# A change to a kernel

A Trainium2 kernel in raw Bass. Each change is traced through the code before it is run; then its result is given, and at the end why.

## The inputs

From the reference program:

~~~python
kernel_name = 'mk_xattn_ffn_d2_seqx_r8_54e696'
~~~

The reference program's inputs, by name, type and shape:

~~~text
x: float32 [32, 128, 128]
ctx_1024: float32 [32, 128, 128]
L0_xattn_w_q: float32 [128, 128]
L0_xattn_b_q: float32 [128]
L0_xattn_w_k: float32 [128, 128]
L0_xattn_b_k: float32 [128]
L0_xattn_w_v: float32 [128, 128]
L0_xattn_b_v: float32 [128]
L0_xattn_w_o: float32 [128, 128]
L0_xattn_b_o: float32 [128]
L0_ffn_gate_w: float32 [8, 128]
L0_ffn_expert_w: float32 [8, 128, 128]
L1_xattn_Wq: float32 [128, 128]
L1_xattn_bq: float32 [128]
L1_xattn_Wk: float32 [128, 128]
L1_xattn_bk: float32 [128]
L1_xattn_Wv: float32 [128, 128]
L1_xattn_bv: float32 [128]
L1_xattn_Wo: float32 [128, 128]
L1_xattn_bo: float32 [128]
L1_ffn_router_w: float32 [128, 8]
L1_ffn_gate_proj: float32 [8, 128, 352]
L1_ffn_up_proj: float32 [8, 128, 352]
L1_ffn_down_proj: float32 [8, 352, 128]
~~~

## The kernel

This version passes the check below. Parts that the changes do not touch are left out, as marked.

~~~python
from contextlib import ExitStack
import concourse.bass as bass
from concourse import mybir
ALU = mybir.AluOpType
ACT = mybir.ActivationFunctionType
AX_X = mybir.AxisListType.X
F32 = mybir.dt.float32
BF16 = mybir.dt.bfloat16
FP16 = mybir.dt.float16
I32 = mybir.dt.int32
B = 32
T = 128
D = 128
H = 16
DH = D // H
G = 4
NG = B // G
GT = G * T
VW = DH + 1
H2 = H // 2
RUNS = ((0, 0, 3), (3, 0, 2), (5, 0, 1))
K_RUNS = ((0, 0, 3), (3, 1, 2), (5, 2, 1))
PROD = 6 * DH
HALF = 64
AHEAD = 3
QK_BUFS = 3
QK_IN = 16 * 2 * 2 * len(RUNS)
STORED = 16
C4 = 4
NC = H // C4
E = 8
F = 352
FCH = ((0, 128), (128, 128), (256, 96))
SLOTS = 2 * B + E
# ... lines 35 to 40 stand in the diff
    return max(count, 0) if isinstance(count, int) else count
class Group:
    def __init__(self, turn, p):
        self.turn, self.p, self.n = turn, p, turn * 2 + p
    def after(self):
        return Group(self.turn, 1) if self.p == 0 else Group(self.turn + 1, 0)
    def before(self):
        return Group(self.turn, 0) if self.p == 1 else Group(self.turn - 1, 1)
class Seq:
    def __init__(self, g, b):
        self.g, self.b, self.m, self.p, self.turn = g, b, g.n * G + b, b % 2, g.n * (G // 2) + b // 2
    def ahead(self, k):
        if 0 <= self.b + k < G:
            return Seq(self.g, self.b + k)
        return Seq(self.g.after(), self.b + k - G) if k > 0 else Seq(self.g.before(), self.b + k + G)
def all_groups(eng, body, count=NG):
    for n in range(count):
        body(Group(n // 2, n % 2))
def middle_groups(eng, body, count=NG):
    for n in range(1, count - 1):
        body(Group(n // 2, n % 2))
def seq(n):
    return 0 <= n < B
class Batch:
    def __init__(self, i, start, count):
        self.i, self.p, self.start, self.count, self.last = i, i % ROWS, start, count, start + count - 1
        self.halves = count // G
        self.halves_before = start // G
        self.sent_before = 0
    def applies(self, b):
        return self.last + 5 + b // G
    def turns(self, h):
        return self.last + 6 + h
    def scores(self):
        return self.last + 5 + self.halves
    def counts(self):
        return self.scores() + 2
    def moves(self, b):
        return self.counts() + 1 + b
def batches(counts):
    out, start, sent = [], 0, [0] * ROWS
    for i, c in enumerate(counts):
        out.append(Batch(i, start, c))
        out[i].sent_before = sent[i % ROWS]
        sent[i % ROWS] += SENT * c
        start += c
    return out
SENT = 16 * 2
# ... lines 89 to 94 stand in the diff
LAST_TILES = Group(NQ // 2 - 1, 1)
class Stage:
    def __init__(self, sync, tensor, scalar, vector, gpsimd):
        self.sync, self.tensor, self.scalar, self.vector, self.gpsimd = sync, tensor, scalar, vector, gpsimd
def build(nc, a, out):
    ctx = ExitStack()
    in_use = []
    def sem(name):
        in_use.append(nc.alloc_semaphore(name=name))
        return in_use[-1]
    def clear_semaphores():
        nc.clear_and_free_semaphores(in_use)
        nc.all_engine_barrier()
        in_use.clear()
    def scratch(name, shape, dt):
        return nc.dram_tensor(name, shape, dt, kind="Internal").ap()
    with ctx:
        def sb(name, shape, dt=F32, to=ctx):
            return to.enter_context(nc.sbuf_tensor(name, shape, dt))
        banks = ctx.enter_context(nc.psum_tensor("bank", [128, 8 * 512], F32))
# ... lines 115 to 122 stand in the diff
        ident4h = sb("ident4h", [128, 4, HALF], BF16)
        future_h = sb("future_h", [128, 2, 128], BF16)
        earlier_tokens = sb("earlier_tokens", [128, 128], BF16)
        all_tokens = sb("all_tokens", [128, 128], BF16)
        tile_no_i, tile_no = sb("tile_no_i", [128, SLOTS], I32), sb("tile_no", [128, SLOTS])
        wq = [sb(f"wq{l}", [128, D]) for l in range(2)]
        wk = [sb(f"wk{l}", [128, D]) for l in range(2)]
        wv = [sb(f"wv{l}", [128, D]) for l in range(2)]
        wo = [sb(f"wo{l}", [128, D]) for l in range(2)]
        bq = [sb(f"bq{l}", [128, 1]) for l in range(2)]
        bk = [sb(f"bk{l}", [128, 1]) for l in range(2)]
        bv = [sb(f"bv{l}", [128, D]) for l in range(2)]
        bo = [sb(f"bo{l}", [128, D]) for l in range(2)]
        expert0_w = sb("expert0_w", [128, E, D])
        gate0_w = sb("gate0_w", [128, E])
        x_res = sb("x_res", [128, B, D])
        minus_half, minus_one, epsilon = (sb(k, [128, G]) for k in ("minus_half", "minus_one", "epsilon"))
# ... lines 140 to 146 stand in the diff
        weights_in = nc.alloc_semaphore(name="weights_in")
        pick = sb("pick", [128, H2, T], BF16)
        attn = ExitStack()
        qq = [sb(f"qq{p}", [128, H2, GT], BF16, attn) for p in range(QK_BUFS)]
        kk = [sb(f"kk{p}", [128, H2, GT], BF16, attn) for p in range(QK_BUFS)]
        values = [sb(f"values{l}", [128, B, H, VW], to=attn) for l in range(2)]
        early_in = [nc.alloc_semaphore(name=f"early_in{l}") for l in range(2)]
        def load_side(eng, l, g, side, signal):
            tile, src, runs = (qq, q_parts[g], RUNS) if side == "q" else (kk, k_parts[l][g], K_RUNS)
            for slot, part, count in runs:
                by_half = src[part:part + count].rearrange("c d (a i) t -> a (c d) i t", a=2)
                for s in range(2):
                    row = s * HALF + slot * DH
                    eng.dma_start(tile[g % QK_BUFS][row:row + count * DH], by_half[s]).then_inc(signal, 16)
        def store_parts(eng, to, tile, signal):
            eng.dma_start(to.rearrange("c d h t -> (d h) c t"), tile[:]).then_inc(signal, 16)
        def prepare():
            loaded, zeroed = sem("p_loaded"), sem("p_zeroed")
            turned, kept, made, counted = sem("p_turned"), sem("p_kept"), sem("p_made"), sem("p_counted")
            picked, halved = sem("p_picked"), sem("p_halved")
            with ExitStack() as own, nc.Block() as block:
                w_raw = [sb(f"w_raw{i}", [128, D], to=own) for i in range(4)]
                qk_raw = [sb(f"qk_raw{i}", [128, D], to=own) for i in range(2)]
                e_raw = sb("e_raw", [128, E, D], to=own)
                g_raw = sb("g_raw", [E, D], to=own)
                loads = [(w_raw[i][:], a[n]) for i, n in enumerate(
                    ("L0_xattn_w_q", "L0_xattn_w_k", "L0_xattn_w_v", "L0_xattn_w_o"))]
                loads += [(g_raw[:], a["L0_ffn_gate_w"]),
                          (e_raw[:], a["L0_ffn_expert_w"].rearrange("e f h -> f e h")),
                          (qk_raw[0][:], a["L1_xattn_Wq"]), (qk_raw[1][:], a["L1_xattn_Wk"]),
                          (wv[1][:], a["L1_xattn_Wv"]), (wo[1][:], a["L1_xattn_Wo"])]
                for l, pre in enumerate(("L0_xattn_b_", "L1_xattn_b")):
                    loads += [(bq[l][:], a[pre + "q"].rearrange("(h d) -> d h", d=DH)),
                              (bk[l][:], a[pre + "k"].rearrange("(h d) -> d h", d=DH)),
                              (bv[l][:], a[pre + "v"].partition_broadcast(128)),
                              (bo[l][:], a[pre + "o"].partition_broadcast(128))]
                @block.sync
                def _(sp):
                    for to, src in loads:
                        sp.dma_start(to, src, allow_slow_non_contiguous=True).then_inc(loaded, 16)
                    sp.wait_ge(loaded, 16 * len(loads))
                    sp.wait_ge(made, 4)
                    for a in range(2):
                        to = slice(a * HALF, (a + 1) * HALF)
                        for k in range(2):
                            of = slice(k * HALF, (k + 1) * HALF)
                            sp.dma_start(future_h[to, k, :], future[of, :]).then_inc(halved, 16)
                        sp.dma_start(ident4h[to, :, :], ident4[0:HALF, :, 0:HALF]).then_inc(halved, 16)
                    sp.wait_ge(halved, 96)
                @block.gpsimd
                def _(pool):
                    pool.memset(ident[:], 0.0).then_inc(zeroed, 1)
                    pool.memset(ident4[:], 0.0).then_inc(zeroed, 1)
                    pool.memset(future[:], 0.0).then_inc(zeroed, 1)
                    pool.memset(pick[:], 0.0).then_inc(zeroed, 1)
                    pool.memset(earlier_tokens[:], 1.0).then_inc(zeroed, 1)
                    pool.memset(all_tokens[:], 1.0)
                    pool.iota(tile_no_i[:], pattern=[[1, SLOTS]], base=0, channel_multiplier=0).then_inc(counted, 1)
                    pool.memset(minus_half[:], -0.5).then_inc(made, 1)
# ... lines 206 to 219 stand in the diff
                                       pattern=[[0, 4], [-1, 128]], channel_multiplier=1).then_inc(made, 1)
                    pool.affine_select(out=future[:], in_=future[:], compare_op=ALU.is_ge, fill=NEG, base=0,
                                       pattern=[[1, 128]], channel_multiplier=-1).then_inc(made, 1)
                    pool.affine_select(out=earlier_tokens[:], in_=earlier_tokens[:], compare_op=ALU.is_gt, fill=0.0,
                                       base=0, pattern=[[1, 128]], channel_multiplier=-1)
                    for i in range(4):
                        if i:
                            pool.wait_ge(picked, i)
                        pool.affine_select(out=pick[:], in_=pick[:], compare_op=ALU.not_equal, fill=1.0,
                                           base=-(i // 2 * HALF + i % 2 * H2), pattern=[[-1, H2], [0, T]],
                                           channel_multiplier=1).then_inc(picked, 1)
                    for l in range(2):
                        pool.memset(values[l][:, :, :, DH:VW], 1.0)
                @block.tensor
                def _(pe):
                    pe.wait_ge(loaded, 16 * len(loads))
                    pe.wait_ge(made, 4)
                    for i in range(4):
                        pe.transpose(bank[0][:, i * D:(i + 1) * D], w_raw[i][:], ident[:])
                    for e in range(E):
                        pe.transpose(bank[1 + e // 4][:, e % 4 * D:(e % 4 + 1) * D], e_raw[:, e, :], ident[:])
                    pe.transpose(bank[3][:, 0:E], g_raw[:], ident[0:E, 0:E]).then_inc(turned, 1)
                @block.vector
                def _(dve):
                    dve.wait_ge(counted, 1)
                    dve.tensor_copy(tile_no[:], tile_no_i[:])
                    dve.wait_ge(loaded, 16 * len(loads))
                    for i, w in enumerate((wq, wk)):
                        dve.tensor_copy(w[1][:].rearrange("p (d h) -> p d h", d=DH),
                                        qk_raw[i][:].rearrange("p (h d) -> p d h", d=DH))
                    dve.wait_ge(turned, 1)
                    for i, w in enumerate((wq, wk)):
                        dve.tensor_copy(w[0][:].rearrange("p (d h) -> p d h", d=DH),
                                        bank[0][:, i * D:(i + 1) * D].rearrange("p (h d) -> p d h", d=DH))
                    for i, w in enumerate((wv, wo)):
                        dve.tensor_copy(w[0][:], bank[0][:, (i + 2) * D:(i + 3) * D])
                    for c in range(2):
                        dve.tensor_copy(expert0_w[:, 4 * c:4 * c + 4, :], bank[1 + c][:].rearrange("p (e d) -> p e d", e=4))
                    dve.tensor_copy(gate0_w[:], bank[3][:, 0:E]).then_inc(kept, 1)
        def row_stats(dve, g, src, ln):
            for t in range(G):
                last = dve.bn_stats(ln.stats[g.p][:, t, :], src[:, t, :])
            last.then_inc(ln.stats_s, 1)
            dve.wait_ge(ln.stats_s, g.n + 1)
            dve.wait_ge(ln.shift_s, earlier(g.n - 1))
            dve.memset(dve_cell[:], 0.0)
            for t in range(G):
                last = dve.bn_aggr(ln.mv[g.p][:, t, :], ln.stats[g.p][:, t, :])
            last.then_inc(ln.mv_s, 1)
        def row_rstd(pool, g, ln):
            pool.wait_ge(ln.mv_s, g.n + 1)
            pool.tensor_tensor(ln.veps[g.p][:], ln.mv[g.p][:, :, 1], epsilon[:], ALU.add).then_inc(ln.veps_s, 1)
            pool.wait_ge(ln.xn_s, earlier(g.n - 1))
            pool.tensor_tensor(ln.minus[g.p][:], ln.mv[g.p][:, :, 0], minus_one[:], ALU.mult)
            pool.wait_ge(ln.veps_s, g.n + 1)
            pool.tensor_tensor(ln.rstd[g.p][:], ln.veps[g.p][:], minus_half[:], ALU.pow).then_inc(ln.rstd_s, 1)
            pool.wait_ge(ln.rstd_s, g.n + 1)
            pool.tensor_tensor(ln.shift[g.p][:], ln.minus[g.p][:], ln.rstd[g.p][:], ALU.mult).then_inc(ln.shift_s, 1)
        def row_apply(act, g, src, ln):
            act.wait_ge(ln.shift_s, g.n + 1)
            for t in range(G):
                last = act.activation(ln.xn[g.p][:, t, :], src[:, t, :], ACT.Identity, scale=ln.rstd[g.p][:, t:t + 1],
                                      bias=ln.shift[g.p][:, t:t + 1])
            last.then_inc(ln.xn_s, 1)
        class Norm:
            def __init__(self, name, own):
                two = lambda k, shape: [sb(f"{name}_{k}{p}", shape, to=own) for p in range(2)]
                self.stats, self.mv = two("stats", [128, G, 6]), two("mv", [128, G, 2])
                self.veps, self.minus, self.rstd, self.shift = (two(k, [128, G]) for k in ("veps", "minus", "rstd", "shift"))
                self.xn = two("xn", [128, G, D])
                self.stats_s, self.mv_s, self.veps_s, self.rstd_s, self.shift_s, self.xn_s = (
# ... lines 291 to 293 left out
        def project():
# ... lines 295 to 300 left out
            with ExitStack() as own, nc.Block() as block:
                two = lambda k, shape, dt=F32: [sb(f"pj_{k}{p}", shape, dt, own) for p in range(2)]
                ln = Norm("pj_ln", own)
                c_g, c_t, x_t = two("c", [128, G, D]), two("ct", [128, GT]), two("xt", [128, GT])
                parts = [[sb(f"pj_parts{p}{i}", [128, 3, GT], BF16, own) for i in range(3)] for p in range(2)]
                rest = [sb(f"pj_rest{i}", [128, GT], to=own) for i in range(3)]
# ... lines 307 to 313 left out
                def _(sp):
# ... lines 315 to 319 left out
                    def store(g):
                        for i, (_, _, to) in enumerate(items):
                            sp.wait_ge(part2, g.n * 3 + i + 1)
                            store_parts(sp, to[g.n], parts[g.p][i], kq_out[g.p][i])
# ... lines 324 to 408 left out
                def _(dve):
# ... lines 410 to 419 left out
                    def keep_values(g):
                        for l in range(2):
                            dve.wait_ge(v_ps, g.n * 2 + l + 1)
                            dve.tensor_tensor(
                                values[l][:, g.n * G:(g.n + 1) * G, :, 0:DH],
                                v_bank[l][:].rearrange("t (b h d) -> t b h d", b=G, d=DH),
                                bv[l][:].unsqueeze(1).broadcast_to([128, G, D]).rearrange("t b (h d) -> t b h d", d=DH),
# ... lines 427 to 436 left out
                def _(pool):
# ... lines 438 to 442 left out
                    def bias(g):
                        pool.wait_ge(ln.xn_s, g.n + 1)
                        pool.tensor_tensor(x_of(g), x_of(g), bo[0][:].unsqueeze(1).broadcast_to([128, G, D]), ALU.add)
# ... lines 446 to 454 left out
        def attention(l, own):
# ... lines 456 to 464 left out
            PAIRS = NC // 2
            ST = 2 if causal else 3
            END = B + 3
            neg_max = [sb(f"nm{l}{p}", [128, H], to=own) for p in range(2)]
            max_parts = [sb(f"mp{l}{p}", [128, 2, HALF], BF16, own) for p in range(2)]
            max_t = [sb(f"mt{l}{p}", [128, T], BF16, own) for p in range(3)]
            probs_pair = [sb(f"pr{l}{u}", [128, 2 * C4 * T], to=own) for u in range(PAIRS)]
            probs = [probs_pair[c // 2][:, c % 2 * C4 * T:(c % 2 + 1) * C4 * T] for c in range(NC)]
            o_t = [sb(f"ot{l}{p}", [128, C4 * T], to=own) for p in range(2)]
            rec = [sb(f"rc{l}{p}", [128, H], to=own) for p in range(2)]
            o_n = [sb(f"on{l}{p}", [128, D], to=own) for p in range(2)]
            o_nt = [sb(f"ont{l}{p}", [128, T], to=own) for p in range(2)]
# ... lines 477 to 479 left out
            if causal:
# ... lines 481 to 487 left out
                new = lambda name, shape, dt=F32: sb(f"rr{name}", shape, dt, own)
                row = [new(f"row{p}", [128, 2, BMAX, ROW]) for p in range(ROWS)]
# ... lines 490 to 497 left out
                place, place_i = new("place", [128, 2, BMAX]), [new(f"pli{p}", [128, 2, BMAX], I32) for p in range(ROWS)]
                free, base = new("free", [128, E]), new("base", [128, E])
                count, tiles, first, value = (new(k, [128, E]) for k in ("count", "tiles", "first", "value"))
# ... lines 501 to 521 left out
            def on_tensor(pe):
                def hide(pair, of):
                    for turn in range(2):
                        for a in range(2):
                            to = pair[a].rearrange("p (j c) -> p j c", c=T)
                            pe.matmul(to[:, :, half(turn, HALF)], of[half(a, HALF), turn, :], ident4h[half(a, HALF), :, :],
# ... lines 528 to 550 left out
                def scores_t(n, u):
# ... lines 552 to 556 left out
                    to = [st_bank[(k + a) % ST] for a in range(2)]
                    for j in range(C4):
                        for a in range(2):
                            pe.matmul(to[a][:, j * T:(j + 1) * T], kk[buf][half(a, PROD), u * C4 + j, t],
                                      qq[buf][half(a, PROD), u * C4 + j, t], start=True, stop=False, skip_group_check=True)
                        for a in range(2):
                            mm = pe.matmul(to[a][:, j * T:(j + 1) * T], pick[half(a, HALF), u * C4 + j, :],
                                           max_t[n % 3][half(a, HALF), :], start=False, stop=True, skip_group_check=True)
                    mm.then_inc(st_ps, 1)
                def mix(n, c):
# ... lines 567 to 574 left out
                    for j in range(C4):
                        mm = pe.matmul(o_bank[32 * j:32 * j + VW, c * T:(c + 1) * T],
                                       values[l][:, n, c % 2 * H2 + c // 2 * C4 + j, :], probs[c][:, j * T:(j + 1) * T],
                                       start=True, stop=True)
                    mm.then_inc(pv_s, 1)
                def turn_output(n):
                    pe.wait_ge(ot_s, n + 1)
                    pe.wait_ge(norm_s, n)
                    for c in range(NC):
                        to = c % 2 * PAIRS + c // 2
                        mm = pe.transpose(ot_bank[:, to * T:(to + 1) * T], o_t[n % 2][:, c * T:(c + 1) * T], ident[:])
# ... lines 586 to 607 left out
                def count_tokens(bt):
# ... lines 609 to 612 left out
                    for b in range(bt.count):
                        mm = pe.matmul(r_bank[:, (b + 1) * E:(bt.count + 1) * E].rearrange("t (b e) -> t b e", e=E),
                                       all_tokens[:], of[:, b:b + 1, :].broadcast_to([128, bt.count - b, E]),
# ... lines 616 to 728 left out
            def on_vector(dve):
# ... lines 730 to 741 left out
                def normalise(n):
# ... lines 743 to 747 left out
                    dve.tensor_tensor(o_n[n % 2][:].rearrange("q (h d) -> q h d", d=DH), view[:, :, 0:DH],
                                      rec[n % 2][:].unsqueeze(2).broadcast_to([128, H, DH]), ALU.mult
# ... lines 750 to 770 left out
                def of_batch(bt):
                    some, shape = slice(0, bt.count), [128, bt.count, E]
                    return some, shape, r_bank[:, 0:bt.count * E].rearrange("t (b e) -> t b e", e=E), (
                        lambda x: x[:, some].unsqueeze(2).broadcast_to(shape))
                def choose(bt, part):
                    some, shape, sc, wide = of_batch(bt)
                    ranks = rank[:, 0, :].unsqueeze(1).broadcast_to(shape)
# ... lines 778 to 796 left out
                def locate(bt, part):
                    some, shape, before, wide = of_batch(bt)
                    hots, hp = hot[:, :, some], hot_pos[:, :, some]
                    if part == 0:
                        dve.wait_ge(count_ps, bt.i + 1)
                        step(dve.tensor_tensor(pos[:, some], before, free[:].unsqueeze(1).broadcast_to(shape), ALU.add))
                        dve.tensor_tensor(free[:], free[:], r_bank[:, bt.count * E:(bt.count + 1) * E], ALU.add)
                        step(dve.tensor_tensor(hp, hots, pos[:, some].unsqueeze(1).broadcast_to([128, 2, bt.count, E]),
# ... lines 805 to 814 left out
                def list_tiles():
                    step(dve.tensor_tensor(count[:], free[:], base[:], ALU.subtract))
                    step(dve.scalar_tensor_tensor(
                        out=more[:], in0=tile_no[:, 0:B].unsqueeze(1).broadcast_to([128, E, B]), scalar=float(T),
                        in1=count[:].unsqueeze(2).broadcast_to([128, E, B]), op0=ALU.mult, op1=ALU.is_lt))
# ... lines 820 to 828 left out
                    step(dve.tensor_tensor(first[:], last_tile[:], tiles[:], ALU.subtract))
                    step(dve.scalar_tensor_tensor(out=value[:], in0=first[:], scalar=-float(T), in1=base[:],
                                                  op0=ALU.mult, op1=ALU.add))
                    step(dve.tensor_tensor(jump[:, 0:E - 1], value[:, 1:E], value[:, 0:E - 1], ALU.subtract))
                    step(dve.tensor_scalar(jump[:, E - 1:E], value[:, E - 1:E], -1.0, float(E * LIST - 2 * B * T),
                                           ALU.mult, ALU.add))
                    step(dve.tensor_tensor(passed[:], tile_no[:].unsqueeze(2).broadcast_to([128, SLOTS, E]),
                                           last_tile[:].unsqueeze(1).broadcast_to([128, SLOTS, E]), ALU.is_ge))
                    step(dve.tensor_reduce(expert[:], passed[:], AX_X, ALU.add))
                    step(dve.tensor_scalar(expert[:], expert[:], float(E - 1), None, ALU.min))
                    step(dve.tensor_copy(tile_expert[:], expert[:]))
                    step(dve.tensor_tensor(passed[:], passed[:], jump[:].unsqueeze(1).broadcast_to([128, SLOTS, E]), ALU.mult))
                    step(dve.tensor_reduce(expert[:], passed[:], AX_X, ALU.add))
                    step(dve.scalar_tensor_tensor(out=expert[:], in0=tile_no[:], scalar=float(T), in1=expert[:],
                                                  op0=ALU.mult, op1=ALU.add))
                    dve.tensor_copy(tile_row[:], expert[:]).then_inc(listed_s, 1)
                if causal:
                    for c in both:
                        dve.memset(both[c][:], 0.0).then_inc(no_s, 1)
                    dve.tensor_scalar(free[:], tile_no[:, 0:E], float(LIST), None, ALU.mult)
                    dve.tensor_scalar(base[:], tile_no[:, 0:E], float(LIST), None, ALU.mult).then_inc(no_s, 1)
                    dve.wait_ge(no_s, len(both) + 1)
                for n in range(-AHEAD, END):
                    if seq(n - 3):
                        add(n - 3)
                    if seq(n + AHEAD):
                        reduce_pair(n + AHEAD, 0)
                    if causal and seq(n + 2):
                        low(n + 2)
                    if seq(n - 2):
                        normalise(n - 2)
                    for bt in BATCHES if causal else ():
                        if n == bt.applies(0):
                            deviation(bt)
                        if n == bt.scores() + 1:
                            choose(bt, 1)
                        if n == bt.counts():
                            locate(bt, 0)
                    if seq(n + AHEAD):
                        reduce_pair(n + AHEAD, 1)
                    if n == -1:
                        dve.wait_ge(max_s, AHEAD * PAIRS)
                        dve.memset(o_bank[:], 0.0).then_inc(zero_s, 1)
                    if causal and seq(n - 4):
                        aggregate(n - 4)
                    if causal and seq(n - 3):
                        stats(n - 3)
                    for bt in BATCHES if causal else ():
                        if n == bt.scores():
                            choose(bt, 0)
                        if n == bt.scores() + 1:
                            choose(bt, 2)
                        if n == bt.counts():
                            locate(bt, 1)
                if causal:
                    list_tiles()
            def on_gpsimd(pool):
                def mask(n, u):
                    pool.wait_ge(exp_s, n * NC + 2 * u + 2)
                    pool.affine_select(out=probs_pair[u][:], in_=probs_pair[u][:], compare_op=ALU.is_ge, fill=0.0, base=0,
                                       pattern=[[0, 2 * C4], [1, T]], channel_multiplier=-1).then_inc(masked_s, 1)
                def split(n):
                    high_half, low_half, of = halves_of_maxima(n)
                    pool.wait_ge(max_s, (n + 1) * PAIRS)
                    pool.wait_ge(mt_ps, earlier(n - 1))
                    pool.tensor_copy(high_half, of).then_inc(hi_s, 1)
                    pool.wait_ge(hi_s, n + 1)
                    pool.tensor_tensor(low_half, of, high_half, ALU.subtract).then_inc(split_s, 1)
                def power(bt):
                    some = slice(bt.start, bt.start + bt.count)
                    pool.wait_ge(mv_s, bt.start + bt.count)
                    pool.tensor_tensor(veps[:, some], mv[:, some, 1], epsilon[:], ALU.add).then_inc(veps_s, 1)
                    pool.wait_ge(veps_s, bt.i + 1)
                    pool.tensor_tensor(rstd[:, some], veps[:, some], minus_half[:], ALU.pow).then_inc(power_s, 1)
                def tag(bt):
                    pool.wait_ge(moved[bt.p], bt.sent_before)
                    pool.iota(row[bt.p][:, :, 0:bt.count, D + 1:ROW].bitcast(I32), pattern=[[1, 2], [2, bt.count], [1, 1]],
# ... lines 906 to 911 stand in the diff
                        pool.wait_ge(tagged, bt.i + 1)
                    pool.indirect_dma_start(
                        sorted_in[:], bass.IndirectOffsetOnAxis(ap=place_i[bt.p][:, k, b:b + 1], axis=0),
                        row[bt.p][:, k, b, :], None).then_inc(moved[bt.p], 16)
                def moves(n, k):
                    for bt in BATCHES if causal else ():
                        for b in range(bt.count):
                            if n == bt.moves(b):
                                move(bt, b, k)
                for p in range(2):
                    pool.memset(max_parts[p][:], 0.0).then_inc(cleared, 1)
                pool.wait_ge(cleared, 2)
                for n in range(-AHEAD, END):
                    for bt in BATCHES if causal else ():
                        if n == bt.applies(0):
                            power(bt)
                    if causal and seq(n):
                        mask(n, 0)
                    if not causal and seq(n + 2):
                        split(n + 2)
                    moves(n, 0)
                    if causal and seq(n):
                        mask(n, 1)
                    moves(n, 1)
                    for bt in BATCHES if causal else ():
                        if n == bt.turns(0):
                            tag(bt)
            stage = Stage(on_sync, on_tensor, on_scalar, on_vector, on_gpsimd)
            if causal:
                stage.banks_read = ((max_s, B * PAIRS), (exp_s, B * NC), (ot_s, B), (norm_s, B), (y_s, B), (weighed_s, len(BATCHES)))
                stage.listed = listed_s
                stage.rows_moved = [(moved[p], sum(SENT * bt.count for bt in BATCHES if bt.p == p)) for p in range(ROWS)]
            return stage
# ... lines 945 to 951 stand in the diff
            q_turned, q_kept, q_ps = s("q_turned"), s("q_kept"), s("q_ps")
            part0, rest0, part1, part2 = s("part0"), s("rest0"), s("part1"), s("part2")
            with ExitStack() as own, nc.Block() as block:
                two = lambda name, shape, dt=F32: [sb(f"e0{name}{p}", shape, dt, own) for p in range(2)]
                ln, q_ln = Norm("e0_ln", own), Norm("e0_qln", own)
                xn_t, q_t = (two(k, [128, G * D]) for k in ("xt", "qt"))
                top, best = two("top", [128, G]), two("best", [128, G])
                tie, ranked = two("tie", [128, G, E]), two("rk", [128, G, E])
# ... lines 960 to 965 stand in the diff
                    return x_res[:, g.n * G:(g.n + 1) * G, :]
                def x_flat(g):
                    return x_of(g).rearrange("t g d -> t (g d)")
                @block.sync
                def _(sp):
                    def store_queries(g):
                        sp.wait_ge(part2, g.n + 1)
                        store_parts(sp, q_parts[g.n], parts[g.p], q_out[g.p])
                    def early(g):
                        sp.wait_ge(q_out[g % 2], STORED * (g // 2 + 1))
                        load_side(sp, 1, g, "q", early_in[1])
                    def load_weights():
                        sp.dma_start(router_w[:], a["L1_ffn_router_w"]).then_inc(weights_in, 16)
                        sp.dma_start(gate_w[:], a["L1_ffn_gate_proj"].rearrange("e d f -> d e f")).then_inc(weights_in, 16)
                        sp.dma_start(up_w[:], a["L1_ffn_up_proj"].rearrange("e d f -> d e f")).then_inc(weights_in, 16)
# ... lines 981 to 1001 stand in the diff
                        pool.wait_ge(ln.xn_s, g.n + 1)
                        pool.wait_ge(q_ln.xn_s, earlier(g.n - 1))
                        pool.tensor_tensor(x_flat(g), x_flat(g), ln.xn[g.p][:].rearrange("t g d -> t (g d)"), ALU.add
                                           ).then_inc(sum_s, 1)
                    def cut(g):
                        pool.wait_ge(part1, g.n + 1)
                        pool.tensor_tensor(parts[g.p][:, 2, :], rest[:], parts[g.p][:, 1, :], ALU.subtract).then_inc(part2, 1)
                    def bias(g):
                        pool.wait_ge(q_ln.xn_s, g.n + 1)
                        pool.tensor_tensor(x_of(g), x_of(g), bo[1][:].unsqueeze(1).broadcast_to([128, G, D]), ALU.add)
                    row_rstd(pool, FIRST, ln)
# ... lines 1013 to 1018 stand in the diff
                        row_rstd(pool, g.before(), q_ln)
                        if not last:
                            add_rows(g.after())
                        cut(g.before())
                        bias(g.before())
                    middle_groups(pool, body)
                    body(LAST, last=True)
                    row_rstd(pool, LAST, q_ln)
                    cut(LAST)
                    bias(LAST)
                @block.vector
                def _(dve):
                    def stats(g):
                        row_stats(dve, g, x_of(g), ln)
                    def route(g):
                        view, p = sc_bank[:, 0:G * E].rearrange("t (g e) -> t g e", e=E), g.p
                        dve.wait_ge(sc_ps, g.n + 1)
                        dve.tensor_reduce(top[p][:], view, AX_X, ALU.max).then_inc(top_s, 1)
                        dve.wait_ge(top_s, g.n + 1)
                        dve.tensor_tensor(tie[p][:], view, top[p][:].unsqueeze(2).broadcast_to([128, G, E]), ALU.is_ge
                                          ).then_inc(tie_s, 1)
                        dve.wait_ge(tie_s, g.n + 1)
                        dve.tensor_tensor(ranked[p][:], tie[p][:], rank[:], ALU.mult).then_inc(rank_s, 1)
                        dve.wait_ge(rank_s, g.n + 1)
                        dve.tensor_reduce(best[p][:], ranked[p][:], AX_X, ALU.max).then_inc(best_s, 1)
                        dve.wait_ge(best_s, g.n + 1)
                        dve.wait_ge(hot_ps, earlier((g.n - 1) * E))
                        dve.tensor_tensor(hot[p][:], ranked[p][:], best[p][:].unsqueeze(2).broadcast_to([128, G, E]),
                                          ALU.is_equal).then_inc(hot_s, 1)
                    def choose(g, e):
                        dve.wait_ge(hot_ps, g.n * E + e + 1)
                        dve.wait_ge(y_ps, earlier(g.n * E + e - 1))
                        dve.tensor_tensor(chosen[e % 2][:], hot_bank[e % 2][:], xn_t[g.p][:], ALU.mult).then_inc(chosen_s, 1)
                    def add(g):
                        dve.wait_ge(z_ps, g.n + 1)
                        dve.wait_ge(sum_s, g.n + 1)
                        dve.tensor_tensor(x_flat(g), z_bank[:], x_flat(g), ALU.add).then_inc(z_s, 1)
                    def query_stats(g):
                        dve.wait_ge(z_s, g.n + 1)
                        row_stats(dve, g, x_of(g), q_ln)
                    def query_rest(g):
                        dve.wait_ge(part0, g.n + 1)
                        dve.wait_ge(part2, earlier(g.n))
                        dve.scalar_tensor_tensor(out=rest[:], in0=q_bank[:], scalar=bq[1][:], in1=parts[g.p][:, 0, :],
                                                 op0=ALU.add, op1=ALU.subtract).then_inc(rest0, 1)
                    def body(g, first=False, last=False):
                        choose(g, 0)
                        if not last:
                            stats(g.after())
                        choose(g, 1)
                        if not first:
                            add(g.before())
                        choose(g, 2)
                        if not first:
                            query_stats(g.before())
                        choose(g, 3)
                        choose(g, 4)
                        choose(g, 5)
                        choose(g, 6)
                        if not last:
                            route(g.after())
                        choose(g, 7)
                        if not first:
                            query_rest(g.before())
                    stats(FIRST)
                    route(FIRST)
                    body(FIRST, first=True)
                    middle_groups(dve, body)
                    body(LAST, last=True)
                    add(LAST)
                    query_stats(LAST)
                    query_rest(LAST)
                @block.tensor
                def _(pe):
# ... lines 1093 to 1105 left out
                    def spread(g, e):
# ... lines 1107 to 1109 left out
                        for t in range(G):
                            mm = pe.matmul(hot_bank[e % 2][:, t * T:(t + 1) * T],
                                           hot[g.p][:, t, e:e + 1].broadcast_to([128, 128]), ident4[:, 0, :],
# ... lines 1113 to 1136 left out
                    def body(g, first=False, last=False):
                        if first:
# ... lines 1139 to 1142 left out
                        for e in range(E):
# ... lines 1144 to 1150 left out
                            if e == 5 and not first:
                                turn_queries(g.before())
                            if e == 6 and not first:
# ... lines 1154 to 1159 left out
                    body(FIRST, first=True)
# ... lines 1161 to 1166 left out
                def _(act):
# ... lines 1168 to 1194 left out
                    def body(g, first=False, last=False):
# ... lines 1196 to 1198 left out
                        if not first:
# ... lines 1200 to 1203 left out
                        if not first:
# ... lines 1205 to 1207 left out
                    body(FIRST, first=True)
# ... lines 1209 to 1214 left out
        def run_experts(routed, mine):
# ... lines 1216 to 1221 left out
            x_g, x_t, y_g = two("x", [128, G, ROW]), two("xt", [128, GT]), two("y", [128, D])
            share, result, aside = two("sh", [128, G]), two("re", [128, G], I32), sb("exas", [128, G], to=mine)
# ... lines 1224 to 1230 left out
            def on_sync(sp):
# ... lines 1232 to 1234 left out
                def load(g):
                    sp.wait_ge(turned, earlier(g.n - 1))
                    sp.wait_ge(tags_s, earlier(g.n - 1))
                    for t in range(G):
                        at = sp.value_load(tile_row[0:1, bass.ds(g.n * G + t, 1)], min_val=0, max_val=E * LIST + E * T - T)
                        sp.dma_start(x_g[g.p][:, t, :], sorted_in[bass.ds(at, T)]).then_inc(x_in[g.p], 16)
                all_groups(sp, load, NQ)
            def on_gpsimd(pool):
                def send(q):
# ... lines 1244 to 1247 left out
                    pool.indirect_dma_start(
                        results[:], bass.IndirectOffsetOnAxis(ap=result[q.g.p][:, q.b:q.b + 1], axis=0),
# ... lines 1250 to 1254 left out
            def on_tensor(pe):
# ... lines 1256 to 1285 left out
                def body(g, first=False, last=False):
                    experts = {}
                    for t in range(G):
# ... lines 1289 to 1291 left out
                        if not (first and t < 2):
                            down(q.ahead(-2), experts[t - 2] if t >= 2 else expert_of(pe, q.ahead(-2)))
                        if not (first and t < 1):
# ... lines 1295 to 1301 left out
                body(FIRST, first=True)
# ... lines 1303 to 1307 left out
            def on_scalar(act):
# ... lines 1309 to 1329 left out
                def body(g, first=False, last=False):
                    for t in range(G):
                        q = Seq(g, t)
                        gate(q)
                        if not (first and t < 2):
                            keep_out(q.ahead(-2))
                        if not (first and t < 1):
# ... lines 1337 to 1340 left out
                body(FIRST, first=True)
# ... lines 1342 to 1346 left out
            def on_vector(dve):
# ... lines 1348 to 1352 left out
                def keep_tags(g):
# ... lines 1354 to 1357 left out
                    tags = x_g[g.p][:, :, D + 1:ROW].bitcast(I32)
                    dve.scalar_tensor_tensor(out=aside[:].unsqueeze(2), in0=tags, scalar=float(SPARE),
                                             in1=odd_slot[:].unsqueeze(2), op0=ALU.is_ge, op1=ALU.mult).then_inc(aside_s, 1)
# ... lines 1361 to 1374 left out
        def combine(x_dst, ran):
            s = lambda name: sem(f"co_{name}")
            y_in, first_s, sum_s, x_out = [s(f"y_in{n}") for n in range(NG)], s("first"), s("sum"), s("x_out")
            by_token = results[0:SPARE].rearrange("(t c) d -> t (c d)", t=T)
# ... lines 1379 to 1403 left out
        with ExitStack() as own:
            cross = attention(0, own)
# ... lines 1406 to 1424 left out
        with ExitStack() as own:
            causal = attention(1, own)
            experts = run_experts(causal, own)
# ... lines 1428 to 1458 left out
def kernel(**inputs):
# ... lines 1460 to 1470 left out
    return ran.results[0]["out"]
~~~

## The check

Each version is built for the chip and then run in the instruction-level simulator with its race detector on. The run must end, and the outputs must be finite and agree with the reference within bounds. A version can fail by a data race, a semaphore race, a deadlock, NaN or inf, wrong values, a read of memory that it has not written, or a refusal by the build. The simulator fills memory that was never written with NaN and refuses most reads of bytes that still belong to an earlier tile.

## Change 1, to the kernel above

~~~diff
--- before.py
+++ after.py
@@ -35,6 +35,7 @@
 ROW = D + 2
 LIST = B * T + T
 SPARE = 2 * B * T
+PAD = LIST // T // 3
 NEG = -1e30
 EPS = 1e-5
 def earlier(count):
@@ -89,6 +90,7 @@
 BMAX = 4
 ROWS = 3
 BATCHES = batches((BMAX,) * (B // BMAX))
+FILLED = 16 * (3 * E + 1)
 WEIGHTS_IN = 16 * (3 + len(FCH))
 FIRST, LAST = Group(0, 0), Group(NG // 2 - 1, 1)
 NQ = SLOTS // G
@@ -115,8 +117,8 @@
         bank = [banks[:, i * 512:(i + 1) * 512] for i in range(8)]
         q_parts = scratch("q_parts", (NG, 3, DH, H, GT), BF16)
         k_parts = scratch("k_parts", (2, NG, 3, DH, H, GT), BF16)
-        sorted_in = scratch("sorted_in", (E * LIST + E * T, ROW), F32)
-        results = scratch("results", (SPARE + 2 * T, D), F32)
+        sorted_in = scratch("sorted_in", (E * LIST + PAD * T, ROW), F32)
+        results = scratch("results", (SPARE + 2 * PAD * T, D), F32)
         ident = sb("ident", [128, 128])
         ident4 = sb("ident4", [128, 4, 128], BF16)
         future = sb("future", [128, 128], BF16)
@@ -140,7 +142,7 @@
         pool_cell, dve_cell = sb("pool_cell", [128, NC]), sb("dve_cell", [128, 1])
         rank = sb("expert_rank", [128, G, E])
         odd_slot = sb("odd_slot", [128, G])
-        padding = sb("padding", [128, 1, ROW])
+        filled = nc.alloc_semaphore(name="filled")
         gate_w, up_w, down_w = sb("gate_w", [128, E, F]), sb("up_w", [128, E, F]), sb("down_w", [128, E, len(FCH), D])
         router_w = sb("router_w", [128, E])
         tile_expert, tile_row = sb("tile_expert", [128, SLOTS], I32), sb("tile_row", [128, SLOTS], I32)
@@ -206,14 +208,11 @@
                     pool.memset(epsilon[:], EPS)
                     pool.memset(minus_one[:], -1.0)
                     for t in range(G):
-                        pool.memset(odd_slot[:, t:t + 1], float(t % 2 * T))
+                        pool.memset(odd_slot[:, t:t + 1], float(t % 2 * PAD * T))
                     pool.memset(pool_cell[:], 0.0)
                     for e in range(E):
                         pool.memset(rank[:, :, e], float(E - e))
-                    pool.memset(padding[:], 0.0).then_inc(zeroed, 1)
-                    pool.wait_ge(zeroed, 6)
-                    pool.iota(padding[:, :, ROW - 1:ROW].bitcast(I32), pattern=[[1, 1], [1, 1]], base=SPARE,
-                              channel_multiplier=1)
+                    pool.wait_ge(zeroed, 5)
                     pool.affine_select(out=ident[:], in_=ident[:], compare_op=ALU.not_equal, fill=1.0, base=0,
                                        pattern=[[-1, 128]], channel_multiplier=1).then_inc(made, 1)
                     pool.affine_select(out=ident4[:], in_=ident4[:], compare_op=ALU.not_equal, fill=1.0, base=0,
@@ -906,6 +905,7 @@
                               base=bt.start * 2, channel_multiplier=2 * B).then_inc(tagged, 1)
                 def move(bt, b, k):
                     if b == 0 and k == 0:
+                        pool.wait_ge(filled, FILLED)
                         pool.wait_ge(placed_s, bt.i + 1)
                         pool.wait_ge(weighed_s, bt.i + 1)
                         pool.wait_ge(laid_s, bt.halves_before + bt.halves)
@@ -945,7 +945,7 @@
         def experts0():
             s = lambda name: sem(f"e0_{name}")
             q_out = [s(f"q_out{p}") for p in range(2)]
-            filled = s("filled")
+            blank, tagged = s("blank"), s("tagged")
             sum_s, turned, kept, sc_ps = s("sum"), s("turned"), s("kept"), s("sc_ps")
             top_s, tie_s, rank_s, best_s, hot_s = s("top"), s("tie"), s("rank"), s("best"), s("hot")
             hot_ps, chosen_s, y_ps, y_s, z_ps, z_s = s("hot_ps"), s("chosen"), s("y_ps"), s("y"), s("z_ps"), s("z")
@@ -960,6 +960,7 @@
                 hot = two("hot", [128, G, E], BF16)
                 chosen, y_t = two("ch", [128, GT]), sb("e0y", [128, GT], to=own)
                 parts, rest = two("parts", [128, 3, GT], BF16), sb("e0rest", [128, GT], to=own)
+                padding = values[0][:].rearrange("p b h w -> p (b h w)")[:, 0:PAD * ROW].rearrange("p (n d) -> p n d", d=ROW)
                 t_bank, sc_bank, hot_bank, y_bank, z_bank, qt_bank, q_bank = (
                     bank[0], bank[1], bank[2:4], bank[4], bank[5], bank[6], bank[7])
                 def x_of(g):
@@ -981,21 +982,22 @@
                         for f, (f0, fn) in enumerate(FCH):
                             sp.dma_start(down_w[0:fn, :, f, :], a["L1_ffn_down_proj"][:, f0:f0 + fn, :].rearrange("e f d -> f e d")
                                          ).then_inc(weights_in, 16)
-                    def fill(first, n):
-                        sp.dma_start(sorted_in[first:first + n * T].rearrange("(n p) d -> p n d", p=T),
-                                     padding[:, 0:1, :].broadcast_to([128, n, ROW])).then_inc(filled, 16)
+                    def fill(first):
+                        sp.dma_start(sorted_in[first:first + PAD * T].rearrange("(p n) d -> p (n d)", p=T),
+                                     padding.rearrange("p n d -> p (n d)")).then_inc(filled, 16)
                     for g in range(QK_BUFS):
                         load_side(sp, 1, g, "k", early_in[1])
                     load_weights()
-                    fill(E * LIST, E)
+                    sp.wait_ge(tagged, 1)
+                    fill(E * LIST)
                     for n in range(NG):
-                        fill(n * LIST, LIST // T)
                         store_queries(Group(n // 2, n % 2))
                         if n >= 2 and n - 2 < QK_BUFS:
                             early(n - 2)
+                        for third in range(3):
+                            fill(n * LIST + third * PAD * T)
                     for p in range(2):
                         sp.wait_ge(q_out[p], STORED * (NG // 2))
-                    sp.wait_ge(filled, 16 * (E + 1))
                 @block.gpsimd
                 def _(pool):
                     def add_rows(g):
@@ -1013,6 +1015,10 @@
                     add_rows(FIRST)
                     row_rstd(pool, FIRST.after(), ln)
                     add_rows(FIRST.after())
+                    pool.memset(padding, 0.0).then_inc(blank, 1)
+                    pool.wait_ge(blank, 1)
+                    pool.iota(padding[:, :, ROW - 1:ROW].bitcast(I32), pattern=[[1, PAD], [1, 1]], base=SPARE,
+                              channel_multiplier=PAD).then_inc(tagged, 1)
                     def body(g, last=False):
                         if not last:
                             row_rstd(pool, g.after(), ln)
~~~

### Trace

1. Hunks in order.
 - New `PAD = LIST // T // 3`.
 - New `FILLED = 16 * (3 * E + 1)`.
 - `sorted_in` and `results` get longer tails.
 - The SBUF tensor `padding` goes; `filled` becomes a build-level semaphore.
 - In `prepare`, `odd_slot` is scaled by PAD, the padding memset and iota go, and the `zeroed` wait drops from 6 to 5.
 - `move` waits for `filled`.
 - `experts0` swaps `filled` for `blank` and `tagged`.
 - `padding` becomes a view of `values[0]`.
 - `fill` is reshaped and reordered, and the final `filled` wait goes.
 - Pool gains a memset and an iota.

2. Numbers. LIST = 32*128+128 = 4224, which is 33 tiles, so PAD = 11 and PAD*T = 1408. 3*1408 = 4224, so three pieces cover a list exactly. NG = 8 = E. Fills issued: 1 + 8*3 = 25, and 25*16 = 400. FILLED = 16*25 = 400. The count matches, and only the full total is waited for, so partial increments of different DMAs cannot satisfy it.

3. Is every row of `sorted_in` filled? `fill(E * LIST)` writes rows 33792 to 35199, the end of a tensor of 33792+1408 rows. For n=0 the pieces start at 0, 1408 and 2816; for n=7 they start at 29568, 30976 and 32384, ending at 33792. There is no gap or overlap. `load` still uses `max_val=E * LIST + E * T - T`; that start plus T is E*LIST+1024, within 1408 of tail.

4. Are the shapes legal? `values[0]` holds 32*16*9 = 4608 floats per partition, and the view takes 11*130 = 1430 of them. The source is `[128, 1430]`. The destination `"(p n) d -> p (n d)"` with p=128 also gives `[128, 1430]`; its n step of 130 and d step of 1 merge. Partitions are dim 0 on the SBUF side, as the Trainium skill's SBUF page requires of an access pattern. With one 5720-byte run per partition there are few descriptors. The iota output `[128, 11, 1]` fits `[[1, PAD], [1, 1]]`.

5. Do the tags stay unique within one scatter? Partition p, entry n gets SPARE + 11p + n and lands at row first + 11p + n. So a filler row r carries SPARE + (r mod 1408), every `first` being a multiple of 1408. Any 128 consecutive rows have distinct tags, even across a piece boundary. This satisfies the DMA page's rule that scatter indices be unique in one DMA.

6. Do the tags stay in bounds? Even tiles use SPARE to SPARE+1407. Odd tiles add `t % 2 * PAD * T` = 1408, reaching SPARE+2815. `results` has SPARE+2816 rows. `keep_tags` compares in fp32; 8192+2815 is far below 2^24. Adjacent tiles have opposite parity, including t=3 to the next t=0, so they cannot meet. Tiles two apart can meet; before the change their fillers shared SPARE+p likewise, and `send`'s waits are left out. The new tags cause no meeting at a shorter distance.

7. `zeroed` waits. The printed increments are `ident`, `ident4`, `future`, `pick` and `earlier_tokens`: five. The sixth belonged to the removed padding memset. `wait_ge(zeroed, 5)` therefore still covers all five before the affine selects, and the removed iota was the only other consumer.

8. Who else uses `values[0]` when Pool blanks it? Writers are the ones memset in `prepare` and `keep_values` in `project`. The reader is `mix` in the cross attention (l=0). `experts0` opens its own `nc.Block()`. The lines that sequence the cross block before it are left out, but layer 0's experts take the rows that cross attention produces. The causal attention reads `values[l]` with l=1. No printed later use of `values[0]` remains.

9. Is the filler ready before DMA reads it? Pool runs `memset(...).then_inc(blank, 1)`, waits for `blank` 1, then the iota increments `tagged`. SP runs `sp.wait_ge(tagged, 1)` before `fill(E * LIST)`. Both are completion increments, and nobody writes the view afterwards. `add_rows` and `row_rstd` touch `x_res`, the `ln` tiles and the constants `epsilon`, `minus_one` and `minus_half`, not the view.

10. Can SP waiting for `tagged` form a cycle? Pool reaches the memset after `add_rows(FIRST.after())`, which needs `ln.xn_s` 2. That needs DVE `stats(FIRST.after())`, run after `choose(FIRST, 0)`, hence PE's `spread` of group 0. SP's later work is `store_queries`, whose effect is `q_out`; the parts are first reused at group 2. `choose(FIRST, 0)` waits for `hot_ps` and `earlier(-1)`, which is 0. The printed lines leading to `tagged` need nothing from SP behind its wait. The ACT and PE bodies are partly left out, but the Pool instructions before the insertion already ran in that order.

11. The removed `sp.wait_ge(filled, 16 * (E + 1))`. Fills may now outlive the block. Is their source still owned? `values` is entered on `attn`, not on the block's `own`; the causal attention needs `values[1]`, `qq` and `kk` from the same stack, so `attn` is alive there. `move` waits for FILLED in that stage before its first scatter, so the reads are finished by then. Is the semaphore cleared underneath? `filled` comes from `nc.alloc_semaphore`, outside `in_use`, as `weights_in` does, so `clear_semaphores` leaves it alone. `blank` and `tagged` have their waits inside the block.

12. DRAM order afterwards. A scatter may overwrite filler rows: `pool.wait_ge(filled, FILLED)` stands at `b == 0 and k == 0`, ahead of every batch's first scatter on Pool, whose later `move` calls follow it. Batch 0 has last=3, counts 11 and first move 12. The expert loads read scattered and untouched filler rows; `rows_moved` counts scatters issued after that wait, so fills precede loads through Pool. SP issued every fill in the earlier block, so Pool's wait always ends.

13. Names. `tagged` inside `attention` is that function's own, while experts0's is `e0_tagged`. `filled` resolves in `move` to the build-level object, allocated before use. SBUF shrinks by 520 bytes per partition. The number of live semaphores grows slightly; the total cannot be formed.

14. Weighing. No fault is found in counts, bounds or ordering. The riskiest new access is the fill DMA reading the borrowed `values[0]` past the end of its block. It is closed by `pool.wait_ge(filled, FILLED)` together with `values` living on `attn`. The left-out sequencing and `send` waits keep some doubt. The forecast is a pass.

Verdict before the run: it passes the check (chance of passing: 86 in 100).

### Result

The version passed the check. It also gave the right result on a Trainium2 chip.

## Why change 1 passed

A near version read memory that it had not written, or went out of bounds:

~~~text
RuntimeError: Attempt to read data for sbuf tensor padding (id: 158) accessed memory that's potentially conflicting with
  - rrboth4 (line 115, 
~~~

From that version to this one:

~~~diff
--- before.py
+++ after.py
@@ -961,5 +961,5 @@
                 chosen, y_t = two("ch", [128, GT]), sb("e0y", [128, GT], to=own)
                 parts, rest = two("parts", [128, 3, GT], BF16), sb("e0rest", [128, GT], to=own)
-                padding = sb("padding", [128, PAD, ROW], to=own)
+                padding = values[0][:].rearrange("p b h w -> p (b h w)")[:, 0:PAD * ROW].rearrange("p (n d) -> p n d", d=ROW)
                 t_bank, sc_bank, hot_bank, y_bank, z_bank, qt_bank, q_bank = (
                     bank[0], bank[1], bank[2:4], bank[4], bank[5], bank[6], bank[7])
@@ -985,5 +985,5 @@
                     def fill(first):
                         sp.dma_start(sorted_in[first:first + PAD * T].rearrange("(p n) d -> p (n d)", p=T),
-                                     padding[:].rearrange("p n d -> p (n d)")).then_inc(filled, 16)
+                                     padding.rearrange("p n d -> p (n d)")).then_inc(filled, 16)
                     for g in range(QK_BUFS):
                         load_side(sp, 1, g, "k", early_in[1])
@@ -1016,5 +1016,5 @@
                     row_rstd(pool, FIRST.after(), ln)
                     add_rows(FIRST.after())
-                    pool.memset(padding[:], 0.0).then_inc(blank, 1)
+                    pool.memset(padding, 0.0).then_inc(blank, 1)
                     pool.wait_ge(blank, 1)
                     pool.iota(padding[:, :, ROW - 1:ROW].bitcast(I32), pattern=[[1, PAD], [1, 1]], base=SPARE,
~~~

The weak place is the end of the `experts0` block. The removed `sp.wait_ge(filled, 16 * (E + 1))` used to drain every fill there; now fills can still be reading their SBUF source when the block closes.

Two lines keep that safe. `padding = values[0][:]...` borrows a tensor entered on `attn`, which is still allocated in the causal attention. `pool.wait_ge(filled, FILLED)` in `move` stands before the first scatter; 1 + 8*3 = 25 DMAs give 400, equal to `FILLED`, so only full completion passes. `filled` now comes from `nc.alloc_semaphore`, outside `in_use`.

The near version had the same late fills but took `padding` from `own`, the stack of that block. Its message reports a read of `padding` conflicting with `rrboth4`. That tensor is likely one of the causal stage's `both`, cleared by `dve.memset(both[c][:], 0.0)`, given bytes freed by `own` while a fill was reading. The message breaks off, so the second access is not fully named.

The rule comes from the code and the message: where a compute instruction such as `dve.memset` is the next to write its bytes, an SBUF source must stay allocated until its DMA is known to be complete, unless that instruction is itself ordered after that completion. The Trainium skill agrees that only the full count shows completion.

The trace in hindsight. The forecast was right. Step 11 decided it: it asked whether the source is still owned after the block and closed that with `attn` and the wait in `move`. Recounted: 33 tiles per list, 11*130 = 1430 floats within 4608, 25 fills, and first move of batch 0 at 12 all hold. Step 8 rested on left-out lines for the order of cross attention before `experts0`, and step 6 left `send`'s waits open; the pass bears both out for this input in the simulator, and the chip gave the right result too. Step 11 did not name the tensor that would take freed bytes; the near run likely shows `rrboth4`.

To carry over. When the final wait on a DMA is moved from one block to a later stage, check which stack owns the DMA's SBUF source and that it outlives the new wait, and that the semaphore is not cleared in between.
